# FFN weight binarisation during the last attention groups: sign staged in the idle part of a PSUM bank, with the waits around it rearranged

A Trainium2 kernel in raw Bass, reviewed for correctness before it was run.

## The reference

~~~python
import numpy as np
import jax
import jax.numpy as jnp
def _softmax(x, axis=-1):
    return jax.nn.softmax(x, axis=axis)
def _gelu(x):
    return jax.nn.gelu(x, approximate=True)
def _silu(x):
    return jax.nn.silu(x)
def _sigmoid(x):
    return jax.nn.sigmoid(x)
def _layernorm(x, axis=-1, eps=1e-05):
    m = jnp.mean(x, axis=axis, keepdims=True)
    v = jnp.var(x, axis=axis, keepdims=True)
    return (x - m) / jnp.sqrt(v + eps)
def _scatter_add(tgt, idx, src, axis=0):
    return tgt.at[idx].add(src)
def _segment_sum(src, seg, n):
    return jax.ops.segment_sum(src, seg, n)
kernel_name = 'mk_decoder_preln_d1_seqx_r4_1e4f9d'
def setup_inputs(seed: int=0):
    np.random.seed(seed)
    _w = jnp.asarray
    def _rec_inputs():
        import jax
        import jax.numpy as jnp
        _rk = jax.random.key(seed)
        x = -0.000125 + 0.9999 * jax.random.normal(jax.random.fold_in(_rk, 1), (2, 512, 1024), jnp.float32)
        _lenS = 512 - jax.random.randint(jax.random.fold_in(_rk, 7), (2,), 0, max(1, 512 // 4) + 1, jnp.int32)
        _lenS2 = 1024 - jax.random.randint(jax.random.fold_in(_rk, 8), (2,), 0, max(1, 1024 // 4) + 1, jnp.int32)
        _ctx_4096P = jax.random.normal(jax.random.fold_in(_rk, 11), (2, 16, 1024), jnp.float32)
        _ctx_4096c = jax.random.dirichlet(jax.random.fold_in(_rk, 511), 0.3 * jnp.ones((16,), jnp.float32), (2, 1024))
        _ctx_4096t = jnp.einsum('bsk,bkd->bsd', _ctx_4096c, _ctx_4096P)
        _ctx_4096t = _ctx_4096t * jax.lax.rsqrt(jnp.mean(jnp.square(_ctx_4096t)) + 1e-12) * 0.953939
        ctx_4096 = -5.72187e-05 + 0.999849 * (_ctx_4096t + 0.3 * jax.random.normal(jax.random.fold_in(_rk, 611), (2, 1024, 1024), jnp.float32))
        return (x, ctx_4096)
    x, ctx_4096 = _rec_inputs()
    def _L0_attn_setup():
        import jax, jax.numpy as jnp
        import numpy as np
        HIDDEN = 1024
        NH = 32
        NKV = 8
        HD = 128
        GS = 128
        BASE = 10000.0
        B, S = (2, 512)
        def _dequant(codes, scales):
            w = codes.astype(jnp.float32) - 8.0
            return w * jnp.repeat(scales, GS, axis=0)
        def _rope(x):
            s, d = (x.shape[2], x.shape[3])
            pos = jnp.arange(s, dtype=jnp.float32)
            inv_freq = 1.0 / BASE ** (jnp.arange(0, d, 2, dtype=jnp.float32) / d)
            f = pos[:, None] * inv_freq[None, :]
            cos = jnp.cos(f)[None, None]
            sin = jnp.sin(f)[None, None]
            xe = x[..., ::2]
            xo = x[..., 1::2]
            re = xe * cos - xo * sin
            ro = xo * cos + xe * sin
            return jnp.stack([re, ro], axis=-1).reshape(x.shape)
        key = jax.random.key(seed)
        ks = jax.random.split(key, 9)
        def codes(k, i, o):
            return jax.random.randint(k, (i, o), 0, 16, dtype=jnp.int32)
        def scales(k, i, o):
            return jax.random.uniform(k, (i // GS, o), dtype=jnp.float32) * 0.02
        return {'hidden_states': jax.random.normal(ks[0], (B, S, HIDDEN), jnp.float32), 'q_codes': codes(ks[1], HIDDEN, NH * HD), 'q_scales': scales(ks[2], HIDDEN, NH * HD), 'k_codes': codes(ks[3], HIDDEN, NKV * HD), 'k_scales': scales(ks[4], HIDDEN, NKV * HD), 'v_codes': codes(ks[5], HIDDEN, NKV * HD), 'v_scales': scales(ks[6], HIDDEN, NKV * HD), 'o_codes': codes(ks[7], NH * HD, HIDDEN), 'o_scales': scales(ks[8], NH * HD, HIDDEN)}
    _L0_attn_all = _L0_attn_setup()
    _L0_attn_in = {k: v for k, v in _L0_attn_all.items() if k in ('q_codes', 'q_scales', 'k_codes', 'k_scales', 'v_codes', 'v_scales', 'o_codes', 'o_scales')}
    del _L0_attn_all
    def _L0_xattn_setup():
        import jax, jax.numpy as jnp
        import numpy as np
        QMIN = 0.0
        QMAX = 255.0
        def fake_quant(x, scale, zp):
            s = scale.reshape(())
            z = zp.reshape(())
            q = jnp.clip(jnp.round(x / s + z), QMIN, QMAX)
            return (q - z) * s
        key = jax.random.key(seed)
        k1, k2 = jax.random.split(key)
        B, M, K, N = (4, 512, 1024, 1024)
        x1 = jax.random.normal(k1, (B, M, K), dtype=jnp.float32)
        x2 = jax.random.normal(k2, (B, K, N), dtype=jnp.float32)
        x1_scale = jnp.full((1,), 8.0 / 255.0, dtype=jnp.float32)
        x1_zp = jnp.full((1,), 128.0, dtype=jnp.float32)
        x2_scale = jnp.full((1,), 8.0 / 255.0, dtype=jnp.float32)
        x2_zp = jnp.full((1,), 128.0, dtype=jnp.float32)
        return {'x1': x1, 'x2': x2, 'x1_scale': x1_scale, 'x1_zp': x1_zp, 'x2_scale': x2_scale, 'x2_zp': x2_zp}
    _L0_xattn_all = _L0_xattn_setup()
    _L0_xattn_in = {k: v for k, v in _L0_xattn_all.items() if k in ('x1_scale', 'x1_zp', 'x2_scale', 'x2_zp')}
    del _L0_xattn_all
    def _L0_ffn_setup():
        import jax, jax.numpy as jnp
        import numpy as np
        IN_CHN = 1024
        OUT_CHN = 1024
        def binarize_weights(weight):
            scale = jax.lax.stop_gradient(jnp.mean(jnp.abs(weight), axis=1, keepdims=True))
            bin_no_grad = scale * jnp.sign(weight)
            clipped = jnp.clip(weight, -1.0, 1.0)
            return jax.lax.stop_gradient(bin_no_grad) - jax.lax.stop_gradient(clipped) + clipped
        key = jax.random.key(seed)
        kx, kw = jax.random.split(key)
        x = jax.random.normal(kx, (4, 512, IN_CHN), dtype=jnp.float32)
        weight = jax.random.uniform(kw, (OUT_CHN, IN_CHN), dtype=jnp.float32) * 0.001
        return {'x': x, 'weight': weight}
    _L0_ffn_all = _L0_ffn_setup()
    _L0_ffn_in = {k: v for k, v in _L0_ffn_all.items() if k in ('weight',)}
    del _L0_ffn_all
    return {'x': x, 'ctx_4096': ctx_4096, 'L0_attn_q_codes': _L0_attn_in['q_codes'], 'L0_attn_q_scales': _L0_attn_in['q_scales'], 'L0_attn_k_codes': _L0_attn_in['k_codes'], 'L0_attn_k_scales': _L0_attn_in['k_scales'], 'L0_attn_v_codes': _L0_attn_in['v_codes'], 'L0_attn_v_scales': _L0_attn_in['v_scales'], 'L0_attn_o_codes': _L0_attn_in['o_codes'], 'L0_attn_o_scales': _L0_attn_in['o_scales'], 'L0_xattn_x1_scale': _L0_xattn_in['x1_scale'], 'L0_xattn_x1_zp': _L0_xattn_in['x1_zp'], 'L0_xattn_x2_scale': _L0_xattn_in['x2_scale'], 'L0_xattn_x2_zp': _L0_xattn_in['x2_zp'], 'L0_ffn_weight': _L0_ffn_in['weight']}
def reference(x, ctx_4096, L0_attn_q_codes, L0_attn_q_scales, L0_attn_k_codes, L0_attn_k_scales, L0_attn_v_codes, L0_attn_v_scales, L0_attn_o_codes, L0_attn_o_scales, L0_xattn_x1_scale, L0_xattn_x1_zp, L0_xattn_x2_scale, L0_xattn_x2_zp, L0_ffn_weight):
    import jax
    import jax.numpy as jnp
    def _L0_attn_ref(hidden_states, q_codes, q_scales, k_codes, k_scales, v_codes, v_scales, o_codes, o_scales):
        import jax, jax.numpy as jnp
        import numpy as np
        HIDDEN = 1024
        NH = 32
        NKV = 8
        HD = 128
        GS = 128
        BASE = 10000.0
        B, S = (2, 512)
        def _dequant(codes, scales):
            w = codes.astype(jnp.float32) - 8.0
            return w * jnp.repeat(scales, GS, axis=0)
        def _rope(x):
            s, d = (x.shape[2], x.shape[3])
            pos = jnp.arange(s, dtype=jnp.float32)
            inv_freq = 1.0 / BASE ** (jnp.arange(0, d, 2, dtype=jnp.float32) / d)
            f = pos[:, None] * inv_freq[None, :]
            cos = jnp.cos(f)[None, None]
            sin = jnp.sin(f)[None, None]
            xe = x[..., ::2]
            xo = x[..., 1::2]
            re = xe * cos - xo * sin
            ro = xo * cos + xe * sin
            return jnp.stack([re, ro], axis=-1).reshape(x.shape)
        b, s, _ = hidden_states.shape
        q = hidden_states @ _dequant(q_codes, q_scales)
        k = hidden_states @ _dequant(k_codes, k_scales)
        v = hidden_states @ _dequant(v_codes, v_scales)
        q = q.reshape(b, s, NH, HD).transpose(0, 2, 1, 3)
        k = k.reshape(b, s, NKV, HD).transpose(0, 2, 1, 3)
        v = v.reshape(b, s, NKV, HD).transpose(0, 2, 1, 3)
        q = _rope(q)
        k = _rope(k)
        rf = NH // NKV
        k = jnp.repeat(k, rf, axis=1)
        v = jnp.repeat(v, rf, axis=1)
        scale = HD ** (-0.5)
        causal = jnp.tril(jnp.ones((s, s), dtype=bool))
        mask = jnp.where(causal, 0.0, -jnp.inf).astype(q.dtype)
        scores = jnp.einsum('bhqd,bhkd->bhqk', q, k) * scale + mask[None, None]
        attn = jax.nn.softmax(scores, axis=-1)
        out = jnp.einsum('bhqk,bhkd->bhqd', attn, v)
        out = out.transpose(0, 2, 1, 3).reshape(b, s, NH * HD)
        return out @ _dequant(o_codes, o_scales)
    def _L0_xattn_ref(x1, x2, x1_scale, x1_zp, x2_scale, x2_zp):
        import jax, jax.numpy as jnp
        import numpy as np
        QMIN = 0.0
        QMAX = 255.0
        def fake_quant(x, scale, zp):
            s = scale.reshape(())
            z = zp.reshape(())
            q = jnp.clip(jnp.round(x / s + z), QMIN, QMAX)
            return (q - z) * s
        q1 = fake_quant(x1, x1_scale, x1_zp)
        q2 = fake_quant(x2, x2_scale, x2_zp)
        return jnp.matmul(q1, q2)
    def _L0_ffn_ref(x, weight):
        import jax, jax.numpy as jnp
        import numpy as np
        IN_CHN = 1024
        OUT_CHN = 1024
        def binarize_weights(weight):
            scale = jax.lax.stop_gradient(jnp.mean(jnp.abs(weight), axis=1, keepdims=True))
            bin_no_grad = scale * jnp.sign(weight)
            clipped = jnp.clip(weight, -1.0, 1.0)
            return jax.lax.stop_gradient(bin_no_grad) - jax.lax.stop_gradient(clipped) + clipped
        bw = binarize_weights(weight)
        return jnp.einsum('bsi,oi->bso', x, bw)
    x = x + _L0_attn_ref(_layernorm(x, axis=-1), L0_attn_q_codes, L0_attn_q_scales, L0_attn_k_codes, L0_attn_k_scales, L0_attn_v_codes, L0_attn_v_scales, L0_attn_o_codes, L0_attn_o_scales)
    x = x + _L0_xattn_ref(_layernorm(x, axis=-1), ctx_4096, L0_xattn_x1_scale, L0_xattn_x1_zp, L0_xattn_x2_scale, L0_xattn_x2_zp)
    x = x + _L0_ffn_ref(_layernorm(x, axis=-1), L0_ffn_weight)
    return x
_drawn_inputs = setup_inputs
def setup_inputs(seed=0):
    import zlib
    import numpy as np
    out = dict(_drawn_inputs(seed))
    spreads = {}
    factors = {}
    for name, (base, spread) in spreads.items():
        noise = np.random.default_rng([zlib.crc32(name.encode()), seed]).standard_normal(out[name].shape)
        drawn = base * np.exp(spread * noise) if base else spread * noise
        out[name] = jnp.asarray(drawn.astype(out[name].dtype))
    for name, factor in factors.items():
        out[name] = (out[name] * factor).astype(out[name].dtype)
    return out
~~~

## The kernel before

This version passed the check below.

Parts that the change does not touch are left out, as marked.

~~~python
from contextlib import ExitStack
import numpy as np
import concourse.bass as bass
from concourse import mybir
ALU = mybir.AluOpType
ACT = mybir.ActivationFunctionType
AX_X = mybir.AxisListType.X
F32 = mybir.dt.float32
F16 = mybir.dt.float16
BF16 = mybir.dt.bfloat16
I32 = mybir.dt.int32
U8 = mybir.dt.uint8
P = 128
B, S, D = 2, 512, 1024
NH, NKV, HD, GS = 32, 8, 128, 128
RF = NH // NKV
TT = B * S // P
TB = S // P
KB = D // P
CTX = 1024
NB = D // S
EPS = 1e-5
LN_AT_ONCE = 4
CODE_ZERO = 8.0
SOFT_SCALE = float(HD) ** -0.5
MASKED = -1e30
MAX_FROM = 3e38
QMAX = 255.0
Q_MID = 128.0
TINY = 2.0 ** -60
H_UP = 2.0 ** 10
W_UP = 2.0 ** 12
K_UP = W_UP / 4
Q_UP = W_UP * SOFT_SCALE * 4
P_UP = 2.0 ** 15
O_UP = 2.0 ** 6
F_UP = 2.0 ** 14
PIECE = 512
CHUNK = 8 * PIECE
KV_STREAM = 4 * 8
SLOTS = B * RF
N_SLOTS = NKV * SLOTS
FIRST_PIECES = 2 * B
N_CUT = NH * B
STREAM_FIRST = KV_STREAM + FIRST_PIECES
NEXT_FROM = SLOTS // 2
Q_AHEAD = 2
N_EXACT = 3
RATIO_STEPS = 3 * N_EXACT + 1
EXACT = N_EXACT * P
Q_LEAD = 3
K_TILES = B * NKV
V_TILES = 2 * TT
K_RING = 4
K_BY_ACT = 2
K_BY_DVE = KB - K_BY_ACT
V_ORDER = [0, 1, 2, 3, 8, 9, 10, 11, 4, 5, 6, 7, 12, 13, 14, 15]
V_ALONE = 8
V_STAGES = 8
K_STAGES = 4
V_HERE = V_TILES - 2
BESIDE = [("V", n) for n in range(V_ALONE, V_HERE)] + [("Q", b) for b in range(B)]
PAIRS = K_TILES
Q_TURN_AT = {PAIRS - 3: 0, PAIRS - 1: 1}
Q_SUM_AT = PAIRS - 2
# ... lines 66 to 70 left out
K_LEAD = 3
K_ORDER = ([(h, 0) for h in range(K_LEAD)] + [(0, 1), (1, 1)]
           + [t for h in range(K_LEAD, NKV) for t in ((h, 0), (h - 1, 1))] + [(NKV - 1, 1)])
K_PLACE = [0, 4, 1, 5, 2, 6, 3, 7]
K_AHEAD = 12
K_CUT_AHEAD = K_AHEAD // 2 - 1
Q_CUT_AT = {5 + 2 * n: n for n in range(FIRST_PIECES)}
ABS_FROM = 3
ABS_AT = {x: (2 * (x - ABS_FROM), 2 * (x - ABS_FROM) + 1) for x in range(ABS_FROM, ABS_FROM + KB)}
TABLE_AT = 3
RATIO_FROM = 4
CB = D // P
UNITS = CB // B
O_LAG = 3
V_SLOTS = [(0, 2, 3, 5, 7), (7, 7, 8, 10, 12), (12, 12, 15, 16, 16)]
O_BACK = UNITS * O_LAG
N_UNITS = NH * CB
RING = 2
H3_BY_PE = 1
I1_BY_PE = 3
ADD_PARTS = 4
WF_PAIRS = KB // 2
WF_UNITS = WF_PAIRS * KB
WF_W = 2 * P
WF_FROM = (NKV - WF_PAIRS + 1) * SLOTS
def wf_late(p):
    if p < KB:
        return p
    return p - WF_FROM + KB - 1 if p > WF_FROM else None
def wf_early(p):
    if p < KB:
        return p + 1 if p + 1 < KB else None
    return p - WF_FROM + KB if p >= WF_FROM else None
def wf_loads(p):
    if p == 0:
        return [1, 2]
    if p < KB:
        return [p + 2]
    u = p - WF_FROM + KB + 1
    return [u] if p > WF_FROM and u < WF_UNITS else []
TWO_FROM = N_UNITS - CB
LATE_UNITS = range(3, UNITS)
# ... lines 113 to 128 left out
SCALE_ROW = KV_STREAM
O_ROWS = [(0, 8, 1, 4), (4, 12, 2, 56), (60, 124, 1, 4)]
CTX_GROUPS = B * KB // 4
SCORE_UNITS = [[(3, 0)], [(2, 0), (0, 384)], [(1, 0)]]
SCORE_AT = {0: 0, 1: 128, 2: 384, 3: 768}
SCORE_COL = {3: 0, 2: 1, 0: 2, 1: 3}
PROB_W = 1280
TURN_STEP = 3
TURN_BLOCKS = 3 * TURN_STEP + TB
TURN_W = TURN_BLOCKS * P
TURN_PARTS = [(2, 3), (0, 1)]
TURN_RUNS = [[(2, 4)], [(0, 1), (1, 2)]]
TURNED = 16 * 2 * len(TURN_PARTS)
def build(nc, x_in, ctx_in, codes, scales, q_scales, q_scalars, ffn_w, rope_cos, rope_sin, ident_in, mask_in, out):
    with ExitStack() as ctx:
        def sb(name, shape, dt):
            return ctx.enter_context(nc.sbuf_tensor(name, shape, dt))
        def psum(name):
            return ctx.enter_context(nc.psum_tensor(name, [P, 2, 512], F32))
        def sem(name):
            return ctx.enter_context(nc.semaphore(name))
# ... lines 150 to 180 left out
        sums = sb("sums", [P, 8], F32)
        wf_mean = sb("wf_mean", [P, 2, KB], F32)
        def words(t, pattern, rows):
            return t.rearrange(pattern).bitcast(F32).rearrange("p (r n) -> p r n", r=rows)
# ... lines 185 to 195 left out
        wf_words = w_b[:, 0, CHUNK // 2:CHUNK].bitcast(F32)
        wf_halves = w_b[:, 0, CHUNK - 2 * WF_W:CHUNK].rearrange("p (l n) -> p l n", l=2)
        prob16 = w_b[:, 1, 0:2 * TURN_W].rearrange("p (l n) -> p l n", l=2)
        i1 = w_b[:, 1, 0:2 * D].bitcast(BF16).rearrange("p (r n) -> p r n", r=2)
# ... lines 200 to 221 left out
            r = m % V_STAGES
            return v_flat[:, NKV // 2 + r // 2, r % 2 * B * S:(r % 2 + 1) * B * S].bitcast(F32)
        def v_piece(m, l):
            return v_weights[m // 8][:, l, m % 8 * PIECE:(m % 8 + 1) * PIECE]
        def k_codes(head, kb, n=P):
            at = K_PLACE[head] % 4 * KB * P + kb * P
            return w_a[:, K_PLACE[head] // 4, at:at + n]
        def k_sum_of(m, j):
            return prob[:, j * S:(j + 1) * S] if m % 2 == 0 else x_acc[:, 5, j * S:(j + 1) * S]
        def h_half(t, l):
            return x_acc[:, t, :].bitcast(F16)[:, l * D:(l + 1) * D]
        def k_part(m, l):
            head, b = K_ORDER[m]
            return k_sb[:, head, l, b * S:(b + 1) * S]
        def q_rot(p):
            return work[:, p, 0:S] if known(p) and p < Q_AHEAD else rot[:, :]
        def q_swap_of(p):
            return work[:, p, S:2 * S] if known(p) and p < Q_AHEAD else swapped[:, :]
        late_swap, late_rot = (x_acc[:, 7, j * S:(j + 1) * S] for j in range(2))
        def k_scale_of(m, kb):
            n = 2 * K_ORDER[m][0] + kb // 4
            return k_scale[:, kb % 4, n:n + 1]
        def v_part(n, l):
            i = V_ORDER[n]
            return v_sb[:, i // TT * RF:(i // TT + 1) * RF, l, i % TT, :]
        def bw_pair(q, l):
            if q == 0:
                return w_a[:, l, CHUNK // 2:CHUNK].rearrange("p (j n) -> p j n", j=2)
            return (k_sb[:, :, :, :], v_sb[:, :, :, :, :].rearrange("p h j t d -> p h j (t d)"))[l][
                :, NKV - WF_PAIRS - 1 + q, :, :]
        def wf_place(u):
            if u == 0:
                return ctx_raw[:, 0:WF_W], ctx_raw[:, WF_W:2 * WF_W]
            return wf_words[:, u % 2 * WF_W:(u % 2 + 1) * WF_W], wf_words[:, 2 * WF_W:3 * WF_W]
        def i2_tile(m):
            return i2_place[(m // 2) % 2][:, m // 4, m % 2, :]
        def x1_rows(t, h=None):
            c0, c1 = (0, CB) if h is None else (h * UNITS, (h + 1) * UNITS)
            return x_acc[:, c0:c1, t * P:(t + 1) * P]
        def by_block(row):
            return row.rearrange("p (k t) -> p k t", t=P)
        proj_ps, out_ps, score_ps, side_ps = psum("proj_ps"), psum("out_ps"), psum("score_ps"), psum("side_ps")
        o_banks = [proj_ps, out_ps]
        q_ps, pv_ps = side_ps[:, 0, :], side_ps[:, 1, :]
        def h_bank(t):
            return (side_ps, score_ps)[t % 2]
        def v_bank(n):
            return (out_ps if n in (2, 3) else side_ps if n in (6, 7) else proj_ps)[:, n % 2, :]
        def k_bank(n):
            return (out_ps, score_ps)[n % K_RING // 2][:, n % 2, :]
        def q_bank(p):
            if isinstance(p, int) and p < FIRST_PIECES:
                return (q_ps, pv_ps, q_ps, out_ps[:, 1, :])[p]
            return q_ps
        def late_unit(k):
            return (stage_s[:, :, :], stage_o[:, :, :].bitcast(F32))[k % 2]
        def col_ps(b, h):
            return [q_ps, score_ps[:, 0, :], score_ps[:, 1, :], q_ps][b * NB + h]
        x_landed = [sem(f"x_landed{t}") for t in range(TT)]
        const_landed = sem("const_landed")
        rope_landed = sem("rope_landed")
# ... lines 283 to 346 left out
        ao_hi = sem("ao_hi")
        ao_ready = sem("ao_ready")
        o_done = sem("o_done")
        o_added = sem("o_added")
# ... lines 351 to 367 left out
        wf_clipped = sem("wf_clipped")
        wf_signed = sem("wf_signed")
        wf_diff = sem("wf_diff")
        wf_added = sem("wf_added")
        wf_hi = sem("wf_hi")
        wf_split = sem("wf_split")
        wf_turned = sem("wf_turned")
        x1_normed = sem("x1_normed")
# ... lines 376 to 431 left out
        def _(sp):
# ... lines 433 to 514 left out
            def load_wf(u):
                q, t = divmod(u, KB)
                if u >= 3:
                    sp.wait_ge(wf_added, u - 1)
                sp.dma_start(wf_place(u)[0], wf_rows[t][:, q * WF_W:(q + 1) * WF_W]).then_inc(wf_landed[u % 2], 16)
            def turn_wf(u):
                q, t = divmod(u, KB)
# ... lines 522 to 527 left out
            def body(g, with_ctx=False):
                for i in range(SLOTS):
# ... lines 530 to 539 left out
                    if known(p) and p == N_SLOTS - 1:
                        sp.wait_ge(q_done, N_SLOTS)
                        load_xs(0)
                        load_xs(1)
# ... lines 544 to 576 left out
        def _(pe):
# ... lines 578 to 602 left out
            def v_group(n, kb):
                c, j = divmod(V_ORDER[n], TT)
                pe.wait_ge(v_cut, 8 * c + kb + 1)
                if kb == 0:
# ... lines 607 to 610 left out
                    if n == 2:
                        pe.wait_ge(k_scale_ready, 1)
                    elif n in (4, 5, 8, 9):
                        pe.wait_ge(v_ready, n - 3)
                    elif n >= 10:
                        pe.wait_ge(v_ready, n - 1)
                mm = three_products(v_bank(n), lambda l: hT[:, l, kb, j * P:(j + 1) * P],
# ... lines 618 to 635 left out
            def turn_scales():
                pe.wait_ge(scale_rows_landed, 32)
                pe.wait_ge(h_ready, 2 * TB)
                for c in range(UNITS):
                    mm = pe.transpose(pv_ps[:, c * P:(c + 1) * P], scale_rows[:, c * P:(c + 1) * P], ident[:, :])
                mm.then_inc(rows_turned, 1)
            def q_exact(g, i, e):
# ... lines 643 to 657 left out
            def q_part(g, i, kbs):
# ... lines 659 to 661 left out
                if known(p) and p < Q_AHEAD and kbs[0] % 4 == 0:
                    pe.wait_ge(piece_done, kbs[0] // 4 + 1)
                elif kbs[0] == first:
                    pe.wait_ge(piece_done, g * SLOTS + (2 * h + 2))
                if kbs[0] == first:
                    if known(p) and p == 0:
                        pe.wait_ge(h_ready, 2 * TB)
                    elif known(p) and p == 1:
                        pe.wait_ge(o_table_ready, 1)
                    elif known(p) and p < FIRST_PIECES:
                        pe.wait_ge(q_summed, 1)
                    else:
# ... lines 674 to 713 left out
                            q_part(0, n, range(f % KB, f % KB + 1))
            def v_blocks(a, z):
                for n in range(a, z):
                    v_group(V_HERE + n // KB, n % KB)
            def scores(p, i, g, u, part=slice(None)):
                b, r = i % B, score_bank(i, u)
                if u == 0:
                    if known(p) and p == 0:
                        pe.wait_ge(k_ready, K_ORDER.index((0, 1)) + 1)
                        pe.wait_ge(k_first, K_TILES * K_BY_ACT)
                        pe.wait_ge(k_rest, K_TILES * K_BY_DVE)
                    if known(p) and p == SLOTS - 1:
                        pe.wait_ge(k_ready, K_TILES)
                    pe.wait_ge(q_ready, p + 1)
                units = SCORE_UNITS[u][part]
                if units[0] == SCORE_UNITS[u][0] and not (known(p) and 3 * p + u < 2):
                    pe.wait_ge(exp_done, p * 3 + (u - 1))
                for qb, off in units:
                    w = (qb + 1) * P
                    o = score_ps[:, r, off:off + w]
                    q = [q_sb[:, l, qb * P:(qb + 1) * P] for l in range(2)]
                    k = [k_sb[:, bass.ds(g, 1), l, b * S:b * S + w].rearrange("p a t -> p (a t)") for l in range(2)]
                    pe.matmul(o, q[0], k[0], start=True, stop=False)
                    pe.matmul(o, q[0], k[1], start=False, stop=False)
                    mm = pe.matmul(o, q[1], k[0], start=False, stop=True)
                if units[-1] == SCORE_UNITS[u][-1]:
                    mm.then_inc(s_done[u], 1)
            def weigh(p, i, g):
                b = i % B
                pe.wait_ge(prob_turned, p * TURNED + TURNED)
                if known(p) and p == 0:
                    pe.wait_ge(v_ready, V_HERE)
                else:
                    pe.wait_ge(ao_ready, p)
                order = [(0, 0, 0), (0, 0, 1)] + [(kb, l, m) for kb in range(1, TB) for l, m in ((0, 0), (0, 1), (1, 0))]
                for kb, l, m in order + [(0, 1, 0)]:
                    at = kb + kb * TURN_STEP
                    mm = pe.matmul(pv_ps[:, kb * P:S],
                                   v_sb[:, bass.ds(g, 1), l, b * TB + kb, :].rearrange("p a d -> p (a d)"),
                                   probT[:, m, at:kb + (TB - 1) * TURN_STEP + 1:TURN_STEP, :],
                                   start=(kb, l, m) == (0, 0, 0), stop=(kb, l, m) == (0, 1, 0))
                mm.then_inc(pv_done, 1)
            def o_unit(p, i, k):
                h, cb = unit_of(i, k)
                o = o_banks[k % 2]
                if k == 0:
                    pe.wait_ge(o_codes_done, p - 2)
                    if cb == 0:
                        pe.wait_ge(ao_ready, p - 1)
                if known(p) and p == O_LAG and k < 2:
                    pe.wait_ge(*((v_ready, V_TILES), (q_summed, FIRST_PIECES))[k])
                else:
                    pe.wait_ge(o_added, p * UNITS + (k - O_BACK - 1))
                for b in range(B):
                    for l in range(2):
                        mm = pe.matmul(o[:, b, :], o_codes[:, h % RING, cb * P:(cb + 1) * P],
                                       ao[:, h % 2, l, b * S:(b + 1) * S], start=l == 0, stop=l == 1)
                mm.then_inc(o_done, 1)
            def slot(g, i):
                p = g * SLOTS + i
                prev = (g, i - 1) if i else (g - 1, SLOTS - 1)
                ahead = (g, i + Q_AHEAD) if i < SLOTS - Q_AHEAD else (g + 1, i + Q_AHEAD - SLOTS)
                has_prev = not (known(p) and p == 0)
                has_ahead = not (known(p) and p >= N_SLOTS - Q_AHEAD)
                has_o = not (known(p) and p < O_LAG)
                if known(p) and p == N_SLOTS - 1:
                    scores(p, i, g, 0)
                    o_unit(p - 1, prev[1], 3)
# ... lines 782 to 788 left out
                    weigh(p - 1, prev[1], prev[0])
                    o_unit(N_SLOTS, 0, 0)
                    o_unit(N_SLOTS, 0, 1)
                    return
                v_at = V_SLOTS[p] if known(p) and p < O_LAG else None
# ... lines 794 to 801 left out
                if known(p) and p == O_LAG:
                    o_unit(p, i, 0)
                elif has_o:
                    o_unit(p - 1, prev[1], 3)
                scores(p, i, g, 1, slice(0, 1))
# ... lines 807 to 830 left out
            def two_units(b, k):
                n = TWO_FROM + b * UNITS + k
                if b == 0 and k % 2 == 0:
                    pe.wait_ge(o_codes_done, N_SLOTS - 1 + k // 2)
                if k == 0:
                    pe.wait_ge(ao_ready, (NH - 1) * B + b + 1)
                if b and k < 2:
                    pe.wait_ge(y_copied, k + 2)
# ... lines 839 to 846 left out
            def column_sums(b, h, ks=range(KB)):
# ... lines 848 to 850 left out
                if ks[0] == 0:
                    pe.wait_ge(*[(q_summed, N_SLOTS), (exp_done, 3 * N_SLOTS - 1), (exp_done, 3 * N_SLOTS), (cc_ready, 1)]
                               [b * NB + h])
                for k in ks:
# ... lines 855 to 977 left out
        def _(act):
# ... lines 979 to 1042 left out
            def q_swap(p):
                act.wait_ge(q_done, p + 1)
                if known(p) and p == Q_AHEAD:
                    act.wait_ge(k_summed, K_TILES - 1)
                elif not (known(p) and p < Q_AHEAD):
                    act.wait_ge(q_summed, p)
                if by_parts(p):
# ... lines 1050 to 1076 left out
            def last_scales():
                act.wait_ge(o_added, (N_SLOTS - 1) * UNITS - O_BACK)
                act.activation(o_now[:, (NH - 1) % 2, :], o_table[:, NH - 1, :], ACT.Copy).then_inc(o_now_ready, 1)
            def exps(p, i, u):
# ... lines 1081 to 1101 left out
                free = (q_done, p + (RING - i % B))
                piece(p + FIRST_PIECES, i % 2, q_region(i), Q_UP, free, (EXACT, 0)[i % B])
            def prob_split(p, part):
                act.wait_ge(norm_done, p * 2 + (part + 1))
                if part == 0 and not (known(p) and p == 0):
                    act.wait_ge(prob_turned, p * TURNED)
                for at, to, w in prob_runs(part):
                    ins = act.activation(prob16[:, 0, to:to + w], prob[:, at:at + w], ACT.Copy)
                ins.then_inc(prob_hi[part], 1)
            def ao_part(p, i):
                h, b = divmod(i, B)
                act.wait_ge(pv_done, p + 1)
                if not (known(p) and p < 2 * B):
                    act.wait_ge(o_done, p * UNITS + (-UNITS * b - CB))
                act.activation(ao[:, h % 2, 0, b * S:(b + 1) * S], pv_ps, ACT.Copy, scale=O_UP / P_UP)\
                    .then_inc(ao_hi, 1)
            def abs_load(a):
                t, h = divmod(a, 2)
                if a == 0:
                    act.wait_ge(h_landed[0], 32)
                act.dma_start(abs_in[h], wf_rows[t][:, h * S:(h + 1) * S]).then_inc(abs_landed[h], 16)
            def abs_part(a):
                t, h = divmod(a, 2)
                act.wait_ge(abs_landed[h], 16 * t + 16)
                act.activation(abs_in[h], abs_in[h], ACT.Abs, scale=1.0 / D,
                               accum_out=wf_mean[:, h, t:t + 1]).then_inc(abs_done, 1)
                act.wait_ge(abs_done, a + 1)
                if a + 2 < 2 * KB:
                    abs_load(a + 2)
            def wf_sign(u):
                raw, diff = wf_place(u)
                act.wait_ge(wf_clipped, u + 1)
                if u >= 2:
                    act.wait_ge(wf_split, u)
                act.activation(diff, raw, ACT.Sign).then_inc(wf_signed, 1)
            def wf_upper(u):
                act.wait_ge(wf_added, u + 1)
                if u >= 1:
                    act.wait_ge(wf_turned, 2 * 16 * u)
                act.activation(wf_halves[:, 0, :], wf_place(u)[1], ACT.Copy, scale=F_UP).then_inc(wf_hi, 1)
            def slot(g, i, with_ctx=False):
                p = g * SLOTS + i
                has_prev = not (known(p) and p == 0)
                has_next = not (known(p) and p >= N_SLOTS - 1)
                has_ahead = not (known(p) and p >= N_SLOTS - Q_AHEAD)
                has_piece = not (known(p) and p + FIRST_PIECES >= N_CUT)
                next_q = (g, i + Q_AHEAD) if i < SLOTS - Q_AHEAD else (g + 1, i + Q_AHEAD - SLOTS)
                if i % B and not (known(p) and p < O_LAG):
                    o_scales(g, i)
                if with_ctx:
                    q, _ = ctx_half(g, i)
                    tile = ctx_rows[bass.ds((g - 1) * 4 + i // 2, 1), :, (i % 2) * S:(i % 2 + 1) * S]
                    act.wait_ge(ctx_free, q + 1)
                    act.dma_start(ctx_raw[:, :], tile.rearrange("a p n -> (a p) n")).then_inc(ctx_landed, 16)
                if has_ahead and by_parts(p + Q_AHEAD):
                    q_base(*next_q, 0)
                if has_ahead and by_parts(p + Q_AHEAD):
                    q_base(*next_q, 1)
                exps(p, i, 0)
                if has_ahead and by_parts(p + Q_AHEAD):
                    q_base(*next_q, 2)
                o_cut(p, i)
                if has_next and not by_parts(p + 1):
                    q_hi(p + 1)
                exps(p, i, 1)
                if has_next and by_parts(p + 1):
                    q_hi(p + 1)
                if known(p) and wf_late(p) is not None:
                    wf_upper(wf_late(p))
                if known(p) and p == N_SLOTS - 1:
                    last_scales()
                exps(p, i, 2)
# ... lines 1174 to 1183 left out
                if known(p) and 0 < p < O_LAG:
                    v_evict(V_HERE + p - 1)
                if known(p) and wf_early(p) is not None:
                    wf_sign(wf_early(p))
                if has_ahead and by_parts(p + Q_AHEAD):
                    q_copy(p + Q_AHEAD)
                elif has_ahead:
                    q_swap(p + Q_AHEAD)
                if has_prev and known(p) and p < O_LAG:
# ... lines 1193 to 1196 left out
                prob_split(p, 1)
                if known(p) and p == N_SLOTS - 1:
                    column_part(0, 0)
                if not (known(p) and p < O_LAG):
# ... lines 1201 to 1259 left out
            for x in range(PAIRS):
# ... lines 1261 to 1283 left out
                if x == ABS_FROM + KB - 1:
                    act.dma_start(wf_place(0)[0], wf_rows[0][:, 0:WF_W]).then_inc(wf_first_landed, 16)
            act.preload_act_table(ACT.Exp)
            k_upper(PAIRS - 2)
# ... lines 1288 to 1302 left out
            def x1_sum(t):
                act.wait_ge(x1_scaled, t + 1)
                if t == 0:
                    act.wait_ge(prob_turned, TURNED * N_SLOTS)
                if t >= 2 + I1_BY_PE:
                    act.wait_ge(i1_by_dma[t % 2], 16 * ((t - 2 - I1_BY_PE) // 2 + 1))
# ... lines 1309 to 1323 left out
            def i1_T_part(t):
                act.wait_ge(i1_turned, t + 1)
                if t == 0:
                    act.wait_ge(pv_done, N_SLOTS)
                act.activation(i1_T[:, t % 2, :, :].rearrange("p k t -> p (k t)"),
                               q_ps.bitcast(BF16), ACT.Copy).then_inc(i1T_ready, 1)
# ... lines 1330 to 1381 left out
        def _(pool):
# ... lines 1383 to 1399 left out
            def q_lo(p):
                pool.wait_ge(q_hi_done, p + 1)
                pool.tensor_tensor(q_sb[:, 1, :], q_rot(p), q_sb[:, 0, :], ALU.subtract).then_inc(q_ready, 1)
            def k_convert(m):
                pool.wait_ge(k_landed[m % K_STAGES], 16 * (m // K_STAGES + 1))
                pool.tensor_scalar(k_codes(m // 2, m % 2 * 4, PIECE), k_codes_in(m), -CODE_ZERO, 1.0,
                                   ALU.add, ALU.mult).then_inc(k_cut, 1)
            def v_lower(m):
                pool.wait_ge(v_hi, m + 1)
                pool.tensor_tensor(v_piece(m, 1), v_scaled_in(m), v_piece(m, 0), ALU.subtract).then_inc(v_cut, 1)
            def k_join(m):
                pool.wait_ge(k_rest, (m + 1) * K_BY_DVE)
# ... lines 1412 to 1417 left out
            def k_lower(m):
                pool.wait_ge(k_hi, m + 1)
                pool.tensor_tensor(k_part(m, 1), rot[:, :], k_part(m, 0), ALU.subtract).then_inc(k_ready, 1)
            pool.wait_ge(const_landed, 16 * 2)
            pool.tensor_copy(ident_b[:, :], ident[:, :]).then_inc(const_ready, 1)
            pool.memset(mask_b[:, 0:S - P], 0.0)
            pool.tensor_copy(mask_b[:, S - P:S], swapped[:, 0:P]).then_inc(const_ready, 1)
            def h_lower(t):
                pool.wait_ge(h_upped, t - TB + 1)
                pool.tensor_tensor(h_half(t, 1), hn[:, t % TB, :], h_half(t, 0), ALU.subtract).then_inc(h_lowered, 1)
            for m in range(16):
                v_lower(m)
# ... lines 1430 to 1440 left out
            def wf_clip(u):
                raw, _ = wf_place(u)
                pool.wait_ge(*((wf_landed[u % 2], 16 * ((u + 1) // 2)) if u else (wf_first_landed, 16)))
                pool.tensor_scalar(raw, raw, 1.0, -1.0, ALU.min, ALU.max).then_inc(wf_clipped, 1)
            for x in range(PAIRS):
                if x:
# ... lines 1447 to 1462 left out
            def wf_add(u):
                raw, diff = wf_place(u)
                pool.wait_ge(wf_diff, u + 1)
                pool.tensor_tensor(diff, diff, raw, ALU.add).then_inc(wf_added, 1)
            wf_add(0)
            def body(g, with_ctx=False):
# ... lines 1469 to 1521 left out
        def _(dve):
# ... lines 1523 to 1553 left out
            def piece_lo(n, r, region, up, exact=0):
                w, col = region
                dve.wait_ge(piece_hi, n + 1)
                dve.scalar_tensor_tensor(w[:, 1, col + exact:col + PIECE], stage_s[:, r, exact:PIECE], up,
                                         w[:, 0, col + exact:col + PIECE], ALU.mult, ALU.subtract).then_inc(piece_done, 1)
            def v_scale(m):
                dve.wait_ge(v_up, m + 1)
# ... lines 1561 to 1588 left out
            def late_lower():
                m = K_TILES - 1
                dve.wait_ge(k_hi, K_TILES)
                dve.tensor_tensor(k_part(m, 1), late_rot, k_part(m, 0), ALU.subtract).then_inc(k_ready, 1)
            def v_rest(i):
                dve.wait_ge(v_hi_done, i + 1)
                dve.scalar_tensor_tensor(v_part(i, 1), v_bank(i).rearrange("p (h d) -> p h d", h=RF),
                                         1.0 / (H_UP * W_UP), v_part(i, 0), ALU.mult, ALU.subtract).then_inc(v_ready, 1)
            def h_stats(t):
                dve.wait_ge(x_landed[t], 16)
# ... lines 1599 to 1604 left out
            def h_split(t, us=range(2)):
                for u in us:
                    dve.wait_ge(h_hi, 2 * t + u + 1)
                    dve.scalar_tensor_tensor(hT[:, 1, 4 * u:4 * u + 4, t * P:(t + 1) * P],
                                             h_bank(t)[:, u, :].rearrange("p (k t) -> p k t", k=4), H_UP,
                                             hT[:, 0, 4 * u:4 * u + 4, t * P:(t + 1) * P],
                                             ALU.mult, ALU.subtract).then_inc(h_ready, 1)
            def k_scales():
                dve.wait_ge(rows_turned, 1)
# ... lines 1614 to 1677 left out
            def q_sum(p):
                dve.wait_ge(q_sined, p + 1)
                dve.wait_ge(q_cosed, p + 1)
                if known(p) and p == Q_AHEAD:
                    dve.wait_ge(k_ready, K_TILES - 1)
                elif not (known(p) and p < Q_AHEAD):
                    dve.wait_ge(q_ready, p)
                dve.tensor_tensor(q_rot(p), rot[:, :] if by_parts(p) else q_bank(p), q_swap_of(p), ALU.add)\
                    .then_inc(q_summed, 1)
            def scale_table():
                dve.wait_ge(rows_turned, 2)
                turned = pv_ps.rearrange("p (c r) -> p r c", c=UNITS)
                for s0, row, step, n in O_ROWS:
                    ins = dve.tensor_scalar(
# ... lines 1692 to 1695 left out
            def ratio_step(k):
                rows = q_scale_rows.rearrange("p (h k) -> p h k", k=KB)
                by, of = q_ratio[:, :, :], rows[:, :, 1:N_EXACT]
                per = stats.rearrange("p c h n -> p (c h n)")[:, 0:NH]
                if k:
                    dve.wait_ge(q_ratio_step, k)
                else:
                    dve.wait_ge(scale_rows_landed, 32)
                e = (k - 3) // 3
                if k == 0:
                    ins = dve.tensor_tensor(by, of, of, ALU.mult)
                elif k == 1:
                    ins = dve.tensor_scalar(by, by, TINY * TINY, 2 * TINY, ALU.is_lt, ALU.mult)
                elif k == 2:
                    ins = dve.tensor_tensor(by, by, of, ALU.add)
                elif k < RATIO_STEPS - 1 and k % 3 == 0:
                    ins = dve.reciprocal(per, by[:, :, e])
                elif k < RATIO_STEPS - 1 and k % 3 == 1:
                    ins = dve.tensor_tensor(per, by[:, :, e - 1] if e else rows[:, :, 0], per, ALU.mult)
                else:
                    row, up = (per, 1.0) if k < RATIO_STEPS - 1 else (by[:, :, N_EXACT - 2], Q_UP)
                    c = CB + e
                    dve.tensor_scalar(o_table[:, 0:NH - Q_LEAD, c], row[:, Q_LEAD:NH], up, None, ALU.mult)
                    dve.tensor_scalar(o_table[:, NH - Q_LEAD:NH, c], row[:, NH - Q_LEAD:NH], up, None, ALU.mult)
                    ins = dve.tensor_scalar(o_now[:, 1, c:c + 1], row[:, Q_LEAD - 1:Q_LEAD], up, None, ALU.mult)
                ins.then_inc(q_ratio_step, 1)
            def wf_difference(u):
                raw, diff = wf_place(u)
                if u == 0:
                    dve.wait_ge(mean_ready, 1)
                dve.wait_ge(wf_signed, u + 1)
                dve.scalar_tensor_tensor(diff, diff, wf_mean[:, 0, u % KB:u % KB + 1], raw, ALU.mult, ALU.subtract)\
                    .then_inc(wf_diff, 1)
            def wf_lower(u):
                dve.wait_ge(wf_hi, u + 1)
                dve.scalar_tensor_tensor(wf_halves[:, 1, :], wf_place(u)[1], F_UP, wf_halves[:, 0, :],
                                         ALU.mult, ALU.subtract).then_inc(wf_split, 1)
            for x in range(PAIRS):
                m = x
                k_add(m, 2, 3)
                for n in v_over(x):
                    v_rest(n)
                k_add(m, 4)
                if x in Q_CUT_AT:
                    piece_scale(Q_CUT_AT[x], Q_CUT_AT[x] % 2)
                k_add(m, 5)
                if x in Q_CUT_AT:
                    piece_lo(Q_CUT_AT[x], Q_CUT_AT[x] % 2, q_region(Q_CUT_AT[x]), Q_UP)
                k_add(m, 6, 7)
                if x:
                    k_sum(m - 1)
                if x == Q_SUM_AT:
                    q_sum(0)
                if x in Q_TURN_AT:
                    q_cos(Q_TURN_AT[x])
                if x == TABLE_AT:
                    scale_table()
                if RATIO_FROM <= x < RATIO_FROM + RATIO_STEPS:
                    ratio_step(x - RATIO_FROM)
            dve.wait_ge(abs_done, 2 * KB)
            dve.tensor_tensor(wf_mean[:, 0, :], wf_mean[:, 0, :], wf_mean[:, 1, :], ALU.add).then_inc(mean_ready, 1)
            def maxima(p, i, u):
                dve.wait_ge(const_ready, 2)
# ... lines 1759 to 1783 left out
            def ao_rest(p, i):
                h, b = divmod(i, B)
                dve.wait_ge(ao_hi, p + 1)
                dve.scalar_tensor_tensor(ao[:, h % 2, 1, b * S:(b + 1) * S], pv_ps, O_UP / P_UP,
                                         ao[:, h % 2, 0, b * S:(b + 1) * S], ALU.mult, ALU.subtract)\
                    .then_inc(ao_ready, 1)
            def slot(g, i, with_ctx):
                p = g * SLOTS + i
                has_prev = not (known(p) and p == 0)
                has_next = not (known(p) and p >= N_SLOTS - 1)
                has_ahead = not (known(p) and p >= N_SLOTS - Q_AHEAD)
                has_o = not (known(p) and p < O_LAG)
                has_piece = not (known(p) and p + FIRST_PIECES >= N_CUT)
                n = p + FIRST_PIECES
                p_ge2 = not (known(p) and p < 2)
                if known(p) and p == N_SLOTS - 1:
                    maxima(p, i, 0)
                    ao_rest(p - 2, i - 2)
# ... lines 1802 to 1811 left out
                    o_add(p, i, 1)
                    wf_difference(wf_early(p))
                    o_add(p, i, 2)
                    o_add(p, i, 3)
                    ao_rest(p - 1, i - 1)
                    for k in range(UNITS):
                        o_add(N_SLOTS, 0, k)
                    dve.wait_ge(o_now_ready, NH)
                    return
# ... lines 1821 to 1852 left out
                if with_ctx:
                    q, dst = ctx_half(g, i)
                    dve.wait_ge(ctx_scaled, q + 1)
                    dve.tensor_scalar(dst, ctx_codes, Q_MID, None, ALU.subtract).then_inc(ctx_free, 1)
                if known(p) and wf_late(p) is not None:
                    wf_lower(wf_late(p))
                if has_piece:
                    piece_lo(n, i % 2, q_region(i), Q_UP, (EXACT, 0)[i % B])
                if known(p) and wf_early(p) is not None:
                    wf_difference(wf_early(p))
                if known(p) and 0 < p < 3:
                    (late_sum, late_lower)[p - 1]()
# ... lines 1865 to 1902 left out
            def h3_lo(t):
                for u in range(2):
                    dve.wait_ge(h3_hi, 2 * t + u + 1)
                    dve.scalar_tensor_tensor(h3_T[:, t % 2, 1, 4 * u:4 * u + 4, :],
                                             out_ps[:, u, :].rearrange("p (k t) -> p k t", k=4), H_UP,
                                             h3_T[:, t % 2, 0, 4 * u:4 * u + 4, :],
                                             ALU.mult, ALU.subtract).then_inc(h3_split, 1)
            def h3_low(t):
                dve.wait_ge(h3_upper, 2 * (t - H3_BY_PE) + 2)
                if t > H3_BY_PE:
                    dve.wait_ge(h3_low_turned[(t - 1) % 2], 16 * ((t - 1 - H3_BY_PE) // 2 + 1))
                dve.scalar_tensor_tensor(h3_halves[:, 1, :], h3[t % 2], H_UP, h3_halves[:, 0, :],
                                         ALU.mult, ALU.subtract).then_inc(h3_lower, 1)
            def y_part(t, h):
                dve.wait_ge(ffn_done, 2 * t + h + 1)
# ... lines 1918 to 1925 left out
            row_roots(1, x1_stats(0, 0), 0, lambda: ao_rest(N_SLOTS - 1, SLOTS - 1))
            dve.wait_ge(prob_lo[1], N_SLOTS)
            x1_norm(0, 0)
            add_two(1, 0)
# ... lines 1930 to 1993 left out
def kernel(**inputs):
# ... lines 1995 to 2017 left out
    args = [nc.dram_tensor(k, v.shape, mybir.dt.from_np(v.dtype), kind="ExternalInput").ap()
            for k, v in arrays.items()]
    out = nc.dram_tensor("out_0_dram", (B, S, D), F32, kind="ExternalOutput").ap()
# ... lines 2021 to 2024 left out
~~~

## The change

For the FFN weight units from `KB` on, the sign of the clipped weights goes to the first 256 columns of `pv_ps` instead of the single shared `diff` buffer in SBUF. The scalar engine then no longer waits for the previous unit's lower half to be split before it takes the next sign. That wait moves to the vector engine, which writes `diff`. `pv_ps` is idle between the evacuation of one slot's attention output and the next `weigh`, so `wf_sign` waits on `ao_ready` and `weigh` waits on `wf_diff`.

~~~diff
--- before.py
+++ after.py
@@ -248,8 +248,10 @@
             if q == 0:
                 return w_a[:, l, CHUNK // 2:CHUNK].rearrange("p (j n) -> p j n", j=2)
             return (k_sb[:, :, :, :], v_sb[:, :, :, :, :].rearrange("p h j t d -> p h j (t d)"))[l][
                 :, NKV - WF_PAIRS - 1 + q, :, :]
+        def wf_sign_place(u):
+            return pv_ps[:, 0:WF_W] if u >= KB else wf_place(u)[1]
         def wf_place(u):
             if u == 0:
                 return ctx_raw[:, 0:WF_W], ctx_raw[:, WF_W:2 * WF_W]
             return wf_words[:, u % 2 * WF_W:(u % 2 + 1) * WF_W], wf_words[:, 2 * WF_W:3 * WF_W]
@@ -740,8 +742,10 @@
                     mm.then_inc(s_done[u], 1)
             def weigh(p, i, g):
                 b = i % B
                 pe.wait_ge(prob_turned, p * TURNED + TURNED)
+                if known(p) and WF_FROM <= p + 1 < N_SLOTS:
+                    pe.wait_ge(wf_diff, wf_early(p + 1) + 1)
                 if known(p) and p == 0:
                     pe.wait_ge(v_ready, V_HERE)
                 else:
                     pe.wait_ge(ao_ready, p)
@@ -1128,13 +1132,14 @@
                 act.wait_ge(abs_done, a + 1)
                 if a + 2 < 2 * KB:
                     abs_load(a + 2)
             def wf_sign(u):
-                raw, diff = wf_place(u)
                 act.wait_ge(wf_clipped, u + 1)
-                if u >= 2:
+                if u >= KB:
+                    act.wait_ge(ao_ready, WF_FROM + u - KB - 1)
+                elif u >= 2:
                     act.wait_ge(wf_split, u)
-                act.activation(diff, raw, ACT.Sign).then_inc(wf_signed, 1)
+                act.activation(wf_sign_place(u), wf_place(u)[0], ACT.Sign).then_inc(wf_signed, 1)
             def wf_upper(u):
                 act.wait_ge(wf_added, u + 1)
                 if u >= 1:
                     act.wait_ge(wf_turned, 2 * 16 * u)
@@ -1723,9 +1728,12 @@
                 raw, diff = wf_place(u)
                 if u == 0:
                     dve.wait_ge(mean_ready, 1)
                 dve.wait_ge(wf_signed, u + 1)
-                dve.scalar_tensor_tensor(diff, diff, wf_mean[:, 0, u % KB:u % KB + 1], raw, ALU.mult, ALU.subtract)\
+                if u >= KB:
+                    dve.wait_ge(wf_split, u)
+                dve.scalar_tensor_tensor(diff, wf_sign_place(u), wf_mean[:, 0, u % KB:u % KB + 1], raw,
+                                         ALU.mult, ALU.subtract)\
                     .then_inc(wf_diff, 1)
             def wf_lower(u):
                 dve.wait_ge(wf_hi, u + 1)
                 dve.scalar_tensor_tensor(wf_halves[:, 1, :], wf_place(u)[1], F_UP, wf_halves[:, 0, :],
~~~

## The check

The check is the build for the chip, then a run in the instruction-level simulator with its race detector on. The run must end, and the outputs must be finite and agree with the reference within bounds. The ways it can end:

A. it passes
B. a data race: two accesses to the same memory (SBUF, PSUM or DRAM) that nothing orders, a PSUM bank conflict among them
C. a semaphore race: a wait that different increments can meet, or an increment or clear that is not ordered with a wait and can change what the wait sees
D. deadlock or hang: instructions wait on each other for ever, whether the build finds the cycle, the simulator stops, or the run times out
E. NaN or inf turns up in an output or on the way
F. wrong values: finite, but they differ from the reference by more than the check allows
G. a read of memory that was never written or still holds another tile's data, or an access out of bounds
H. the build refuses the kernel: no space, an operand or instruction that the hardware rules do not allow, or a check of the builder such as low-precision accumulation
I. the chip stops the program with an error

## The review, before the run

**Numbers.** SLOTS = 8, N_SLOTS = 64, KB = 8, WF_FROM = 40 and WF_UNITS = 32. `wf_early(P)` gives units 8..31 for slots 40..63. `wf_late(P)` gives 8..30 for slots 41..63. Unit 7 is finished at slot 7.

**`pv_ps`, before the sign.** In slot P the unit is u = P − 32, and `act.wait_ge(ao_ready, WF_FROM + u - KB - 1)` asks for P − 1 (39 at u = 8, 62 at u = 31). That means `ao_rest(0..P-2)` has finished. `ao_rest(P-2)` waits on `ao_hi`, and `ao_part` waits on `pv_done`. So `weigh(P-2)` and both readers of its result are behind the sign write.

**`pv_ps`, after the sign.** `wf_difference(u)` waits `wf_signed >= u + 1`. `weigh(P-1)` runs in PE slot P and waits `wf_early(P) + 1` = u + 1 on `wf_diff`. Its first matmul has `start=True` over all 512 columns, so the signs are overwritten and not accumulated. `weigh(63)` needs no wait, because unit 31 was covered by `weigh(62)`. Sign u cannot overwrite sign u − 1 too early, since `ao_rest(P-2)` follows `weigh(P-2)`, which waited for `wf_diff` of u − 1.

**Bank.** The Trainium skill's PSUM page makes engines keep apart by bank and quadrant. `q_ps` is the other bank of `side_ps`, so q projections may run beside the sign. The other `pv_ps` users in view (`turn_scales`, `scale_table`, `q_bank` for p < 4, and `h_bank` and `v_bank` where they fall in `side_ps`) are far earlier.

**`diff` in SBUF.** The new `dve.wait_ge(wf_split, u)` puts the write after `wf_lower(u-1)`, which follows `wf_hi`, which follows `wf_added`. The DVE queue must hold `wf_lower(u-1)` before `wf_difference(u)`. It must already have done so, because the old sign waited on the same count. At u = 8, `wf_split >= 8` is met from slot 7.

**`raw`.** `load_wf(u+2)` waits `wf_added >= u + 1`, which follows the difference and the sign. This is unchanged.

**`wf_halves`.** `wf_upper(u)` still follows `wf_added` of u, hence `wf_lower(u-1)`. Removing the ACT wait uncovers nothing.

**Deadlock.** The new edge is `weigh(P-1)` ← `wf_diff(u)` ← `wf_sign(u)`, and `wf_sign` stands after `exps(p, i, 2)`.
- PE must issue every score of slot P before `weigh(P-1)`. In the last slot, `o_unit(N_SLOTS, 0, 0)` directly follows `weigh`, so the units of slot 63 come before it. `o_add(p, i, 1)` ahead of `wf_difference` is therefore met.
- `ao_part(P-1)` must follow `wf_sign` on ACT. The branch for p ≥ O_LAG after `prob_split(p, 1)` looks like its place.
- `ao_rest(P-2)` must precede the difference on DVE. The last slot shows it right after `maxima(p, i, 0)`, and `p_ge2` suggests the same elsewhere.
- Unit u is loaded in SP slot P − 1 or earlier, so a probability turn waiting for `weigh(P-1)` does not hold it back.

**Operands and numerics.** ACT writes fp32 to PSUM. `scalar_tensor_tensor` has one PSUM tensor input, `raw` and the pointer scalar being in SBUF. The shapes are [128, 256] on every side. Signs are exact in fp32, so the arithmetic is unchanged. The new waits use semaphores with one producing engine each.

**Least trust.** The guard `if known(p) and WF_FROM <= p + 1 < N_SLOTS` in `weigh` protects only if PE slots 40..63 are unrolled. ACT and DVE must unroll them for the weight units, but PE had no such need in the lines shown. A PE loop over groups 1..6 would drop the wait for slots 40..55 and race. The author wrote the guard for exactly this range and left the loop bounds alone, which favours groups 5..7 being unrolled. The second doubt is the left-out order of `weigh` against the q projection in regular slots.

Chances: A 0.67, B 0.13, C 0.01, D 0.13, E 0.01, F 0.02, G 0.01, H 0.02, I 0.00.

Forecast: A

## The result

The version passed the check.

## An earlier try

An earlier version of this change failed with a data race:

~~~text
RaceCondition: Single-core race (core 0)
WRITE(w_b) without proper synchronization with prior op READ(w_b) which is DVE instruction #1049, but this WRITE is only synchronized with DVE instructions through #1047.
Prior Instruction I-12966 : DVE TensorScalarPtr wait:S[wf_hi]>=9 out=[dt.float16@w_b_set+3840:[[8192, 128], [1, 256]]] in=[dt.float32@w_b_set+1536:[[4096, 128], [1, 256]], 16384, dt.float16@w_b_set+3584:[[8192, 128], [1, 256]]] op0=AluOpType.mult reverse0=False op1=AluOpType.subtract reverse1=False apply_transpose=False is_tensor_scalar_addr=False is_scalar_tensor_tensor=True is_tensor_tensor_scan=False negate_second_output=False  update:S[wf_split]++1
Current Instruction I-12970 : DVE TensorScalarPtr wait:S[wf_signed]>=10 out=[dt.float32@w_b_set+1536:[[4096, 128], [1, 256]]] in=[dt.float32@side_ps_set+512:[[1024, 128], [1, 256]], dt.float32@wf_mean_set+1:[[16, 128], [1, 1]], dt.float32@w_b_set+1280:[[4096, 128], [1, 256]]] op0=AluOpType.mult reverse0=False op1=AluOpType.subtract reverse1=False apply_transpose=False is_tensor_scalar_addr=False is_scalar_tensor_tensor=True is_tensor_tensor_scan=False negate_second_output=False  update:S[wf_diff]++1
~~~

From that version to this one:

~~~diff
--- before.py
+++ after.py
@@ -1723,18 +1723,20 @@
                     dve.tensor_scalar(o_table[:, 0:NH - Q_LEAD, c], row[:, Q_LEAD:NH], up, None, ALU.mult)
                     dve.tensor_scalar(o_table[:, NH - Q_LEAD:NH, c], row[:, NH - Q_LEAD:NH], up, None, ALU.mult)
                     ins = dve.tensor_scalar(o_now[:, 1, c:c + 1], row[:, Q_LEAD - 1:Q_LEAD], up, None, ALU.mult)
                 ins.then_inc(q_ratio_step, 1)
             def wf_difference(u):
                 raw, diff = wf_place(u)
                 if u == 0:
                     dve.wait_ge(mean_ready, 1)
                 dve.wait_ge(wf_signed, u + 1)
+                if u >= KB:
+                    dve.wait_ge(wf_split, u)
                 dve.scalar_tensor_tensor(diff, wf_sign_place(u), wf_mean[:, 0, u % KB:u % KB + 1], raw,
                                          ALU.mult, ALU.subtract)\
                     .then_inc(wf_diff, 1)
             def wf_lower(u):
                 dve.wait_ge(wf_hi, u + 1)
                 dve.scalar_tensor_tensor(wf_halves[:, 1, :], wf_place(u)[1], F_UP, wf_halves[:, 0, :],
                                          ALU.mult, ALU.subtract).then_inc(wf_split, 1)
             for x in range(PAIRS):
                 m = x
~~~

## Which parts matter

Each of these was run through the same check:

- the change without its part at lines 744 to 744 (from `if known(p) and p == 0:`) of the kernel before: failed with a data race ("PsumBankConflict: PSUM bank conflict (core 0): Activation WRITE(side_ps) and the earlier PE WRITE(side_ps) both use PSUM bank 7, partitions 0-31, and nothing orders them: the earlier instruction is PE instruction #3167 and engine Activation is only synchronized with PE instructions through #3140. Two engines may not access one 2048-byte PSUM bank within the same 32-partition quadrant at the same time, reads included and whether or not their bytes overlap (here partitions 0-127 on PE and 0-127 on Activation): the bank is one single-ported RAM per partitio")
- the change without its part at lines 1132 to 1136 (from `raw, diff = wf_place(u)`) of the kernel before: produced NaN or inf ("NonfiniteError: w_b has 23792 nonfinite elements, 72.607421875%")
- the change without its part at lines 1727 to 1727 (from `dve.scalar_tensor_tensor(diff, diff, wf_mean[:, 0, u % KB:u % KB + 1],`) of the kernel before: passed the check

## Why

The change moves the sign of units 8 to 31 from `diff` to the first 256 columns of `pv_ps`. With `WF_FROM` = 40, slot P treats unit u = P − 32. Three places carry the risk.

**The next `weigh` into the bank.** `pe.wait_ge(wf_diff, wf_early(p + 1) + 1)` holds `weigh(P-1)` until the difference of unit u has read the signs. Without it, the run fails with "Activation WRITE(side_ps) and the earlier PE WRITE(side_ps) both use PSUM bank 7". PE had run ahead, so the late sign could also have landed on a partial or finished attention sum before ACT evacuated it. This run shows too that the `known(p)` guard is live on PE. If no slot met it, removing it would change nothing. For the full version the detector reported no conflict in any slot.

After the wait, `start=(kb, l, m) == (0, 0, 0)` covers all of `pv_ps[:, 0:S]`, so the signs are overwritten, not added to.

**The previous `weigh`.** `act.wait_ge(ao_ready, WF_FROM + u - KB - 1)` asks for P − 1, which means `ao_rest(P-2)` is done. It in turn stands behind `ao_hi` and `pv_done`. A count one smaller would no longer by itself keep the sign off columns that `ao_rest(P-2)` still reads (not run; waits in left-out lines may order them too).

The run with the `wf_sign` part left out reverts this wait and the destination together, so DVE reads `pv_ps` while the signs go to `diff`. It ends in "w_b has 23792 nonfinite elements, 72.607421875%", which is 23792 of 32768 = 128 × 256, the size of one half of `wf_halves`. A likely path is attention sums scaled by `P_UP` = 2^15, times a mean near 0.0005, times `F_UP` = 2^14, overflowing fp16. That path is inferred.

**`diff` in SBUF.** The old sign waited on `wf_split`, and DVE was ordered through `wf_signed`. That detour is gone, so `dve.wait_ge(wf_split, u)` puts the order back. The earlier try lacked it and raced. The prior instruction waits `wf_hi` >= 9, so it is `wf_lower(8)`. The current one waits `wf_signed` >= 10, so it is `wf_difference(9)`. Both belong to slot 41. `wf_lower` stands first in the DVE queue, so the wait cannot block itself.

**What the evidence does not settle.** The run without the part at line 1727 passed. As the diff prints that part, it drops both the wait and the new input, so DVE multiplies whatever an earlier unit left in `diff`. Two things follow.

First, the detector accepted this form without the wait, although it refused the earlier try. One visible difference is that the old form also reads `diff`. Whether that is the reason is not shown.

Second, the value check hardly sees the signs. The weights are `jax.random.uniform(...) * 0.001`, so nearly every sign is 1 and each row of `bw` is its mean up to rounding. Layer norm makes the inputs sum to about zero, so the FFN term nearly cancels. With stale inputs, unit 8 falls to about 2.5e-7, and the later units fall lower still, since each multiplies the result before it. The remaining 256 input columns then give roughly 0.0005 × √(256 × 0.75), about 0.007. The cross-attention term is of order 30. The check's bounds are not shown, but an error of this size evidently passes.

So the `wf_diff` and `wf_split` waits are each backed by a failing run; the `ao_ready` wait was never removed alone. That the sign reaches the difference correctly rests on reading the code: `wf_sign` writes, and `wf_difference` reads, the same `wf_sign_place(u)` under `wf_signed`.

## On a chip

By the Trainium skill's PSUM page, two engines in one bank and quadrant at once make the run end with an error and mostly damage data, so on a chip the `ao_ready` and `wf_diff` waits guard against more than a race report. The simulator pass covers their order. It leaves open the speed gained, and it says little about sign values on silicon, because the test weights are almost all positive (from the reference code).

## The review in hindsight

The forecast was right. Two steps decided it: counting `ao_ready` to P − 1 and `wf_diff` to u + 1 around `pv_ps`, and seeing that `dve.wait_ge(wf_split, u)` replaces an order that used to come through ACT. The earlier try and the bank-conflict run confirm that the `wf_split` and `wf_diff` waits are needed in this form; no run removed the `ao_ready` wait alone.

The place named as least trusted, the `known(p)` guard in `weigh`, turned out to be live. The run without it fails, which it could not do if PE never met the guard. The other doubts concerned the order of left-out lines, and the pass settles them.

One real gap is in "Operands and numerics". The review said the arithmetic is unchanged, but did not ask whether the check could tell if it were not. The reference shows non-negative FFN weights after a layer norm, so the FFN term almost cancels, and a version that ignores the new signs for units 8 to 31 still passed.

## What to carry to other kernels

When a wait is taken off one engine, list every access that was ordered through it, including two instructions of another engine's own queue; here the DVE write of `diff` lost its order after a DVE read. When a temporary moves into a PSUM bank that is idle for a time, check both sides for an edge: one from every reader of the old contents to the new writer, and one from the last reader of the temporary to the next matmul. Count every other engine's access to the same bank and quadrants too, whatever its columns. Check as well whether the test data can reveal a wrong value there, because a run that used stale data instead of the signs passed.
